# A change to a kernel

A Trainium2 kernel in raw Bass. Each change is traced through the code before it is run; then its result is given, and at the end why.

## The inputs

From the reference program:

~~~python
kernel_name = 'mk_sandwich_d1_jaxref_r4_07a4d1'
_drawn_inputs = setup_inputs
def setup_inputs(seed: int=0):
    np.random.seed(seed)
    _w = jnp.asarray
    def _L0_attn_setup():
        import jax, jax.numpy as jnp
        import numpy as np
        from jax import lax
        BLOCK_LEN = 128
        NEG_INF = -1000000000.0
        key = jax.random.key(seed)
        ks = jax.random.split(key, 8)
        N, L, Dm = (2, 2048, 1024)
        W, H, dh = (256, 16, 64)
        s = lambda fan: 1.0 / np.sqrt(fan)
        return {'inputs': jax.random.normal(ks[0], (N, L, Dm), jnp.float32), 'conv_w': jax.random.normal(ks[1], (3, Dm, 3 * W), jnp.float32) * s(3 * Dm), 'conv_b': jnp.zeros((3 * W,), jnp.float32), 'wq': jax.random.normal(ks[2], (W, H, dh), jnp.float32) * s(W), 'bq': jnp.zeros((H, dh), jnp.float32), 'wk': jax.random.normal(ks[3], (W, H, dh), jnp.float32) * s(W), 'bk': jnp.zeros((H, dh), jnp.float32), 'wv': jax.random.normal(ks[4], (W, H, dh), jnp.float32) * s(W), 'bv': jnp.zeros((H, dh), jnp.float32), 'wo': jax.random.normal(ks[5], (H, dh, W), jnp.float32) * s(H * dh), 'bo': jnp.zeros((W,), jnp.float32), 'proj_w': jax.random.normal(ks[6], (W, Dm), jnp.float32) * s(W), 'proj_b': jnp.zeros((Dm,), jnp.float32)}
    _L0_attn_in = _L0_attn_setup()
    def _L0_ffn_setup():
        import jax, jax.numpy as jnp
        import numpy as np
        LORA_R = 16
        SCALE = 16.0 / np.sqrt(16.0)
        NUM_EXPERTS = 4
        TOP_K = 2
        IN_F = 1024
        OUT_F = 1024
        key = jax.random.key(seed)
        k_x, k_a, k_b, k_r = jax.random.split(key, 4)
        x = jax.random.normal(k_x, (2, 512, IN_F), dtype=jnp.float32)
        A = jax.random.normal(k_a, (NUM_EXPERTS, LORA_R, IN_F), dtype=jnp.float32) * (1.0 / np.sqrt(IN_F))
        B = jax.random.normal(k_b, (NUM_EXPERTS, OUT_F, LORA_R), dtype=jnp.float32) * 0.02
        Wr = jax.random.normal(k_r, (NUM_EXPERTS, IN_F), dtype=jnp.float32) * 0.02
        return {'x': x, 'A': A, 'B': B, 'Wr': Wr}
    _L0_ffn_in = _L0_ffn_setup()
    _d = {'L0_attn_inputs': _L0_attn_in['inputs'], 'L0_attn_conv_w': _L0_attn_in['conv_w'], 'L0_attn_conv_b': _L0_attn_in['conv_b'], 'L0_attn_wq': _L0_attn_in['wq'], 'L0_attn_bq': _L0_attn_in['bq'], 'L0_attn_wk': _L0_attn_in['wk'], 'L0_attn_bk': _L0_attn_in['bk'], 'L0_attn_wv': _L0_attn_in['wv'], 'L0_attn_bv': _L0_attn_in['bv'], 'L0_attn_wo': _L0_attn_in['wo'], 'L0_attn_bo': _L0_attn_in['bo'], 'L0_attn_proj_w': _L0_attn_in['proj_w'], 'L0_attn_proj_b': _L0_attn_in['proj_b'], 'L0_ffn_A': _L0_ffn_in['A'], 'L0_ffn_B': _L0_ffn_in['B'], 'L0_ffn_Wr': _L0_ffn_in['Wr']}
    _x0 = _d['L0_attn_inputs']
    _d['L0_attn_inputs'] = jax.random.normal(jax.random.fold_in(jax.random.key(seed), 1), (4, 512, 1024), dtype=_x0.dtype)
    del _x0
    return _d
def setup_inputs(seed=0):
    import zlib
    import numpy as np
    out = dict(_drawn_inputs(seed))
    spreads = {'L0_attn_conv_b': (0.0, 0.1),
     'L0_attn_bq': (0.0, 0.1),
     'L0_attn_bk': (0.0, 0.1),
     'L0_attn_bv': (0.0, 0.1),
     'L0_attn_bo': (0.0, 0.1),
     'L0_attn_proj_b': (0.0, 0.1)}
    factors = {}
    for name, (base, spread) in spreads.items():
        noise = np.random.default_rng([zlib.crc32(name.encode()), seed]).standard_normal(out[name].shape)
        drawn = base * np.exp(spread * noise) if base else spread * noise
        out[name] = jnp.asarray(drawn.astype(out[name].dtype))
    for name, factor in factors.items():
        out[name] = (out[name] * factor).astype(out[name].dtype)
    return out
~~~

## The kernel

This version passes the check below. Parts that the changes do not touch are left out, as marked.

~~~python
import concourse.bass as bass
from concourse import mybir
from contextlib import ExitStack
F32 = mybir.dt.float32
I32 = mybir.dt.int32
F32R = mybir.dt.float32r
ALU = mybir.AluOpType
ACT = mybir.ActivationFunctionType
AX = mybir.AxisListType
P = 128
NB, L, D = 4, 512, 1024
TB = L // P
# ... lines 13 to 16 left out
C_ORDER = [4, 5, 0, 1, 2, 3]
TAPS = 3
FILT = 4
J_ORDER = [0, 3, 1, 2]
L2 = L // 2
H, DH = 16, 64
HP = H // 2
E, R = 4, 16
ER = E * R
LORA_SCALE = 16.0 / 16.0 ** 0.5
TOP_K = 2
EPS = 1e-5
GUESS = float(0x5F3759DF - 2 ** 31 - 2 ** 22)
NEWTON_STEPS = 3
QK_SCALE = 1.0 / DH ** 0.5
NEG_INF = -1e9 / QK_SCALE
CHUNK = 512
HALF = CHUNK // P
HALVES = KD // HALF
SLOTS = FILT * HALVES
ALL = NC * SLOTS
# ... lines 38 to 43 stand in the diff
STATS_ON_ACT = 1
SIDE = [
    (9, "project_out", ("side", "turn") * 2), (10, "norm2", 0, TB), (12, "add_norm2", 0, 1), (13, "add_norm2", 1, 1),
    (14, "add_norm2", 2, 1), (14, "lora_turn", 0), (15, "add_norm2", 3, 1), (16, "x1_stats", 0, 1), (16, "lora_mid", 0),
    (16, "lora_turn", 1), (17, "x1_stats", 1, 1), (18, "x1_stats", 2, 1), (18, "lora_mid", 1), (18, "lora_turn", 2),
    (19, "x1_stats", 3, 1), (20, "norm3", 0, TB), (20, "lora_mid", 2), (20, "lora_turn", 3), (21, "mid_out", 0), (21, "mid_out", 1),
    (22, "lora_mid", 3), (23, "mid_out", 2), (23, "mid_out", 3), (24, "gates", 0, TB), (27, "turn_mid", 0, TB),
    (28, "lora_out", 0, 2, ("side", "turn"), True), (30, "delta_keep", 0, 2), (31, "lora_out", 2, 2), (33, "norm4", 0, TB),
    (36, "out_shift", 0, 2), (37, "out_shift", 2, 2), (37, "out_scale", 0, 2), (38, "out_scale", 2, 2), (39, "store", 0, 2),
    (41, "store", 2, 2),
]
TAIL = [
    ("project_out", ("side", "side", "stream", "stream")), ("norm2", 0, TB), ("warm", "norm2", 22),
    ("add_norm2", 0, 1), ("lora_turn", 0), ("add_norm2", 1, 1), ("lora_turn", 1), ("lora_mid", 0), ("x1_stats", 0, 1),
    ("add_norm2", 2, 1), ("lora_turn", 2), ("lora_mid", 1), ("x1_stats", 1, 1), ("add_norm2", 3, 1), ("lora_turn", 3), ("lora_mid", 2),
    ("x1_stats", 2, 1), ("x1_stats", 3, 1), ("lora_mid", 3), ("norm3", 0, TB), ("mid_out", 0), ("mid_out", 1), ("mid_out", 2),
    ("mid_out", 3), ("warm", "gates", 16), ("gates", 0, TB), ("turn_mid", 0, TB),
    ("lora_out", 0, TB, ("v", "stream", "side", "turn")), ("norm4", 0, TB),
    ("out_shift", 1, 1), ("out_shift", 2, 1), ("out_shift", 3, 1), ("out_scale", 0, TB), ("store", 1, 1), ("out_shift", 0, 1), ("store", 0, 1),
    ("store", 2, 2),
]
# ... lines 65 to 71 stand in the diff
        return [(j, half) for half in range(HALVES) for j in J_ORDER]
    if b == 0:
        return [(j, half) for j in J_ORDER for half in range(HALVES)]
    return [(j, half) for two in ((0, 1), (3, 2)) for half in range(HALVES) for j in two]
def side(b):
    if b < 0:
        return {28 + 2 * t: [("load_x", (1, t))] for t in range(TB)}
    plan = {}
    for s, stage, *args in SIDE:
        plan.setdefault(s, []).append((stage, (b, *args)))
    return plan
def chunk_names():
    names = []
    def conv_names(b, a, z):
        for s in range(a, z):
            names.append(("conv", b, C_ORDER[s // SLOTS], *slot_order(b, s // SLOTS)[s % SLOTS]))
            for stage, args in side(b - 1).get(s, []):
                if stage == "project_out":
                    names.extend(("proj", b - 1, n, kt) for n in range(2) for kt in range(KW))
    done = 0
    for b in range(NB):
        conv_names(b, done, ALL)
        done = 0
        names.extend(("v", b, 0, kt) for kt in range(KW))
        for i in range(HP + LAG):
            if i >= LAG:
                names.append(("wo", b, i - LAG))
            if i < HP:
                names.append(("qk", b, i))
            if i == 0:
                names.extend(("v", b, 1, kt) for kt in range(KW))
            if b + 1 < NB and i in FILL:
                conv_names(b + 1, done, done + FILL[i])
                done += FILL[i]
    names.extend(("proj", NB - 1, n, kt) for n in range(2) for kt in range(KW))
    return names
CHUNKS = chunk_names()
NUMBER = {name: k for k, name in enumerate(CHUNKS)}
def is_summed(name):
# ... lines 111 to 118 stand in the diff
WHOLE = [k for k in range(len(CHUNKS)) if is_whole(k)]
LOADED = [k for k, name in enumerate(CHUNKS) if not is_summed(name) and not is_whole(k)]
KEPT = {}
for k, name in enumerate(CHUNKS):
    if comes_again(name):
# ... lines 124 to 133 stand in the diff
class Plan:
    def __init__(self):
        self.stages, self.known = [], set()
        self.clock, self.pending = 0, []
        self.turns = {"stream": [], "v": [], "turn": [], "side": []}
        self.bank, self.drain = {}, {}
        self.kept = self.loaded = self.brought = self.split = self.added = 0
        self.over = []
        self.later_splits = None
        self.make()
    def put(self, *stage):
        self.stages.append(stage)
        self.known.add(stage)
    def at(self, name):
        return [s[1:] for s in self.stages if s[0] == name]
    def later(self, ticks, step):
        self.pending.append((self.clock + ticks, step))
    def tick(self):
# ... lines 152 to 166 left out
    def load_chunks(self):
# ... lines 168 to 170 left out
        while self.loaded < len(LOADED):
            k, n = LOADED[self.loaded], self.loaded
            name = CHUNKS[k]
            if n >= RAW_SLOTS and ("split", LOADED[n - RAW_SLOTS]) not in self.known:
                break
            if n >= RAW_SLOTS and CHUNKS[LOADED[n - RAW_SLOTS]][:2] == ("conv", 0):
                _, _, c, _, half = CHUNKS[LOADED[n - RAW_SLOTS]]
                if ("sum", NUMBER["conv", 0, c, 3, half]) not in self.known:
                    break
            first = name[:2] == ("conv", 0) and name[3:] == (0, 0)
            if first and C_ORDER.index(name[2]) >= 2:
                before = C_ORDER[C_ORDER.index(name[2]) - 2]
                if ("sum", NUMBER["conv", 0, before, 2, HALVES - 1]) not in self.known:
                    break
            self.put("load", k)
            if first:
                self.put("load_tap1", name[2])
            self.loaded += 1
    def split_chunks(self, upto):
        self.load_chunks()
        while self.added <= min(upto + SUM_LEAD, len(CHUNKS) - 1):
            if CHUNKS[self.added][:2] == ("conv", 0):
                self.put("sum", self.added)
            self.added += 1
        while self.split <= min(upto, len(CHUNKS) - 1):
            k = self.split
            if k >= SPLIT_SLOTS and ("used", k - SPLIT_SLOTS) not in self.known:
                break
# ... lines 199 to 204 stand in the diff
        while upto + 1 < len(CHUNKS) and upto < k + {"conv": LEAD, "qk": QK_LEAD}.get(CHUNKS[upto + 1][0], SLOW_LEAD):
            upto += 1
        return upto
    def use_chunk(self, *name, over=True):
        k = NUMBER[name]
        if self.later_splits is None:
            self.split_chunks(self.ahead(k))
        else:
            self.later_splits = max(self.later_splits, self.ahead(k))
        lead = KEEP_LEAD if name[0] == "conv" and k >= HALF - 1 else 0
        while self.kept < len(KEEP) and KEEP[self.kept] <= k + lead:
            self.put("keep", KEEP[self.kept])
            self.kept += 1
        if over:
            self.over.append((k,))
            self.known.add(("used", k))
    def std(self, norm, b, t0, n):
# ... lines 222 to 225 left out
    def conv(self, b, turn, slot):
        c = C_ORDER[turn]
        if slot == 0 and turn == 1:
            self.drained(("conv", b), "stream")
        self.use_chunk("conv", b, c, *slot_order(b, turn)[slot])
        self.put("conv", b, turn, slot)
        if slot == SLOTS - 1:
# ... lines 233 to 240 left out
    def project_qk(self, b, h, j):
        self.use_chunk("qk", b, h, over=j == 1)
# ... lines 243 to 248 left out
    def turn_prob(self, b, h):
        for g in range(2):
            self.take(("turn_prob", b, h, g), "turn", "prob_t", b, h, g)
        self.put("turn_prob", b, h)
    def attend(self, b, h):
        self.take(("attend", b, h), "stream", "o_low", b, h)
        self.put("attend", b, h)
    def project_wo(self, b, h):
        if h == 0:
            self.drained(("project_wo", b), "side")
        self.use_chunk("wo", b, h)
        self.put("project_wo", b, h)
    def project_out(self, b, kinds=("side",) * TB):
        for t, kind in enumerate(kinds):
            for n in range(2):
                self.take(("project_out", b, t, n), kind, "attn_out", b, t, n)
                for kt in range(KW):
                    self.use_chunk("proj", b, n, kt, over=t == TB - 1)
# ... lines 267 to 284 left out
        for t, kind in zip(range(t0, t0 + n), kinds):
# ... lines 286 to 290 left out
    def conv_chunks(self, b, a, z):
        plan = side(b - 1)
        for s in range(a, z):
            self.tick()
            self.conv(b, s // SLOTS, s % SLOTS)
            for stage, args in plan.get(s, []):
                self.step(stage, *args)
            if b + 1 < NB:
                for t in LOAD_X.get(s, ()) if b else ():
# ... lines 300 to 302 left out
    def step(self, stage, *args):
# ... lines 304 to 307 left out
        if stage in steps:
            steps[stage](*args)
        else:
            self.put(stage, *args)
    def make(self):
        put = self.put
# ... lines 314 to 328 left out
        for kt in range(KD + 1):
# ... lines 330 to 342 left out
            if kt > HALF and kt < KD:
                self.conv(0, 0, kt - HALF - 1)
# ... lines 345 to 348 left out
        for b in range(NB):
# ... lines 350 to 360 left out
            for i in range(HP + LAG):
# ... lines 362 to 365 left out
                if values:
                    self.turn_prob(b, i - 2)
# ... lines 368 to 376 left out
                if head:
                    for part in range(2):
                        put("exp", b, i - 1, 0, part)
# ... lines 380 to 384 left out
                if head:
                    for part in range(2):
                        put("exp", b, i - 1, 1, part)
# ... lines 388 to 402 left out
                if values:
                    self.attend(b, i - 2)
# ... lines 405 to 423 left out
            put("finish_wo", b)
            for t in range(TB):
                put("load_residual", b, t)
        for stage, *args in TAIL:
            self.step(stage, NB - 1, *args)
        self.settle()
class Signal:
    def __init__(self, sem, events):
        self.sem, self.count, self.raised = sem, {e: i + 1 for i, e in enumerate(events)}, 0
# ... lines 433 to 440 left out
class Arrival:
    def __init__(self):
        self.total, self.value = {}, {}
    def expect(self, sem, *event):
        self.total[sem.name] = self.total.get(sem.name, 0) + 16
        self.value[event] = sem, self.total[sem.name]
    def __call__(self, *event):
        return self.value[event]
class Waits:
    def __init__(self, engine):
        self.engine, self.seen = engine, {}
    def wait_ge(self, sem, value):
        if self.seen.get(sem.name, 0) < value:
            self.engine.wait_ge(sem, value)
            self.seen[sem.name] = value
def build(nc, x, conv_w, wq, wk, wv, wo, proj_w, biases, proj_b, aw, b_t, out):
    with ExitStack() as ctx:
        def sb(name, shape, dt=F32):
            return ctx.enter_context(nc.sbuf_tensor(name, shape, dt))
        def sem(name):
            return ctx.enter_context(nc.semaphore(name))
# ... lines 462 to 470 left out
        raw_slots = [sb(f"raw{i}", [P, CHUNK]) for i in range(RAW_SLOTS)]
        w_pair = [sb(f"w_pair{i}", [P, 2, CHUNK], F32R) for i in range(SPLIT_SLOTS)]
# ... lines 473 to 482 left out
        prob = sb("prob", [P, 2, TB, P])
# ... lines 484 to 505 left out
        stats = sb("stats", [P, TB, 2, nc.vector.BN_STATS_DIM])
        varh = sb("varh", [P, TB])
        newton = sb("newton", [P, TB])
        above = sb("above", [P, TB, E, E])
        tied = sb("tied", [P, TB, E, E])
        before = sb("before", [P, TB, E, E])
        rank = sb("rank", [P, TB, E])
        gtop = sb("gtop", [P, TB])
        gexp = sb("gexp", [P, TB, E])
        gate = sb("gate", [P, TB, E])
        gsum = sb("gsum", [P, TB])
        first_sums = sb("first_sums", [P, 2])
        lora_in = sb("lora_in", [P, TB, ER + E])
        mid, logits = lora_in[:, :, 0:ER], lora_in[:, :, ER:ER + E]
        aw_sum = sb("aw_sum", [P, ER + E])
        aw_shift = sb("aw_shift", [P, TB, ER + E])
        mid2, mid_t = (tile[:, :].rearrange("p (t n) -> p t n", t=TB) for tile in (o_lo, o_hi))
        bank = [ctx.enter_context(nc.psum_tensor(f"bank{i}", [P, 512], F32)) for i in range(8)]
# ... lines 524 to 529 stand in the diff
        mixes = conv_out[:, 0:P].rearrange("p (j n) -> p j n", j=2)
        def first_inner(kt):
            kind, i, _ = plan.bank["mix_inner", kt]
            return banks_of[kind][i][:, :].rearrange("p (j n) -> p j n", j=2)
        def first_outer(kt):
            return filt[:, 2 * (kt % 2):2 * (kt % 2) + 2, :]
        def conv_places(b, turn):
            outer_bank, inner_bank = conv_banks[turn % 2]
            if b == 0 and turn == 0:
                return outer_bank, inner_bank, banks_of["side"][1], banks_of["side"][0]
            return outer_bank, inner_bank, inner_bank, outer_bank
        def raw_of(k):
            if k in SUMMED:
                return sums[SUMMED.index(k) % SUMS]
            return raw_slots[LOADED.index(k) % RAW_SLOTS]
        def width_of(k):
            return KW * P if CHUNKS[k][0] == "wo" else CHUNK
        def back(size, b, i, by):
# ... lines 548 to 556 left out
        scored = Signal(sem("scored"), heads("scores"))
        prob_turned = Signal(sem("prob_turned"), heads("turn_prob"))
        attended = Signal(sem("attended"), heads("attend"))
        wo_first = Signal(sem("wo_first"), at("finish_wo"))
# ... lines 561 to 575 left out
        exp_done = Signal(sem("exp_done"), [s[:3] for s in at("exp") if s[3] == 1])
        prob_t_full = Signal(sem("prob_t_full"), heads("turn_prob"))
        o_high = Signal(sem("o_high"), at("attend"))
        po_high = Signal(sem("po_high"), [(b, m) for (b,) in at("finish_wo") for m in range(KW)])
# ... lines 580 to 597 left out
        filters = [CHUNKS[k][2:] + (k,) for (k,) in at("sum")]
        outer_full = Signal(sem("outer_full"), [(c, half) for c, j, half, k in filters if j == 3])
        sum_full = Signal(sem("sum_full"), [(k,) for c, j, half, k in filters if j in (1, 2)])
# ... lines 601 to 611 left out
        po_low_done = Signal(sem("po_low_done"), [(b, m) for (b,) in at("finish_wo") for m in range(KW)])
# ... lines 613 to 621 left out
        lora_low = Signal(sem("lora_low"), [(i,) for i in range(2)])
        ident_steps = Signal(sem("ident_steps"), [("zero",), ("full",)])
        mask_steps = Signal(sem("mask_steps"), [("zero",), ("full",)])
        ones_done = Signal(sem("ones_done"), at("constants"))
        mix_steps = Signal(sem("mix_steps"), [(j, i) for i in range(3) for j in range(2)])
        outer_filtered = Signal(sem("outer_filtered"), at("filter_outer"))
        pad_done = Signal(sem("pad_done"), [(i, col) for i in range(2) for col in (0, L + 1)])
        before_steps = Signal(sem("before_steps"), [(i,) for i in range(E)])
        filt_pool = Signal(sem("filt_pool"), at("filter_x"))
        x_scaled_pool = Signal(sem("x_scaled_pool"), [s for s in at("scale_x") if s[0]])
        split_low_pool = Signal(sem("split_low_pool"), [(k,) for (k,) in at("split") if not low_on_dve(k)])
        m12_summed = Signal(sem("m12_summed"), [s + (i,) for s in at("conv_out") for i in range(2)])
        prob_full_pool = Signal(sem("prob_full_pool"), [s for s in at("normalise") if s[2] == 0])
        s_raw = [sem(f"s_raw{i}") for i in range(RAW_SLOTS)]
        s_work = [sem(f"s_work{t}") for t in range(TB)]
        s_out = [sem(f"s_out{t}") for t in range(TB)]
        s_tap1 = [[sem(f"s_tap1_{i}_{h}") for h in range(HALVES)] for i in range(2)]
        s_small, s_lora, s_aw = sem("s_small"), sem("s_lora"), sem("s_aw")
# ... lines 640 to 649 stand in the diff
                for _ in range(2 if CHUNKS[a[0]][0] == "qk" else 1):
                    raw_full.expect(s_raw[LOADED.index(a[0]) % RAW_SLOTS], a[0])
            elif stage == "load_tap1":
                for half in range(HALVES):
                    tap1_full.expect(s_tap1[C_ORDER.index(a[0]) % 2][half], a[0], half)
            elif stage == "load_x":
                work_full.expect(s_work[a[1]], "x", *a)
            elif stage == "load_residual":
                work_full.expect(s_work[a[1]], "residual", *a)
            elif stage == "store":
                for t in range(a[1], a[1] + a[2]):
                    stored.expect(s_out[t], a[0], t)
        first_scaled = lambda t, half: first_scaled_dve(t, half) if t >= TB // 2 else x_scaled_act(t, half)
        prob_full = lambda b, h, g: prob_full_dve(b, h, g) if g else prob_full_pool(b, h, g)
        split_low = lambda k: split_low_dve(k) if low_on_dve(k) else split_low_pool(k)
        raw_ready = lambda k: sum_full(k) if k in SUMMED else raw_full(k)
        conv_done = lambda b, turn: chunk_used(NUMBER["conv", b, C_ORDER[turn], J_ORDER[-1], HALVES - 1])
        mid_place = lambda b, t: (*plan.bank["lora_mid", b, t - t % 2][:2], t % 2 * 256)
        ones = o_lo[:, 0:P].bitcast(F32)
        v_full = lambda b, n, t: v_part(b, n, t) if t < TB - 1 else chunk_used(NUMBER["v", b, n, KW - 1])
        qk_done = lambda b, h, j: chunk_used(NUMBER["qk", b, h]) if j else q_part(b, h)
        wo_done = lambda b, h: chunk_used(NUMBER["wo", b, h])
        proj_done = lambda b, t, n: proj_part(b, t, n) if t < TB - 1 else chunk_used(NUMBER["proj", b, n, KW - 1])
        c_turn = lambda c: C_ORDER.index(c)
# ... lines 674 to 683 left out
        def tensor_program(pe):
# ... lines 685 to 693 left out
            def use_chunk(*name):
                k = NUMBER[name]
                if is_whole(k):
                    w.wait_ge(*whole_full(k))
# ... lines 698 to 705 left out
            def turn_x(b, kt):
                w.wait_ge(*ident_steps("full"))
# ... lines 708 to 722 left out
            def conv(b, turn, slot):
                c = C_ORDER[turn]
                j, half = slot_order(b, turn)[slot]
                outer_bank, inner_bank, m2_bank, m3_bank = conv_places(b, turn)
                if slot == 0 and turn >= 2:
                    w.wait_ge(*conv_added(b, turn - 2))
                elif slot == 0 and turn == 1:
                    drained(("conv", b))
                elif slot == 0 and b:
# ... lines 732 to 734 left out
                k, wh, wl = use_chunk("conv", b, c, j, half)
# ... lines 736 to 756 left out
            def project_qk(b, h, j):
                if h == 0:
                    w.wait_ge(*conv_added(b, NC - 1))
                k, wh, wl = use_chunk("qk", b, h)
# ... lines 761 to 785 left out
            def turn_prob(b, h):
                for g in range(2):
                    dst = take(("turn_prob", b, h, g))
# ... lines 789 to 792 left out
            def attend(b, h):
                acc = take(("attend", b, h))
# ... lines 795 to 804 left out
            def project_wo(b, h):
                if h == 0:
                    drained(("project_wo", b))
                k, wh, wl = use_chunk("wo", b, h)
# ... lines 809 to 822 left out
            def project_out(b, t, n):
                acc = take(("project_out", b, t, n))
                toks = slice(t * P, (t + 1) * P)
                for kt in range(KW):
                    k, wh, wl = use_chunk("proj", b, n, kt)
# ... lines 828 to 872 left out
            run = {
                "turn_x": turn_x, "mix_inner": mix_inner, "set_up": set_up, "conv": conv, "project_v": project_v, "project_qk": project_qk, "scores": scores,
                "turn_prob": turn_prob, "attend": attend, "project_wo": project_wo, "project_out": project_out,
# ... lines 876 to 878 left out
            for stage, *args in stages:
                if stage in run:
                    run[stage](*args)
        def scalar_program(act):
# ... lines 883 to 904 left out
            def copy_x(b, kt):
# ... lines 906 to 908 left out
                elif b:
# ... lines 910 to 923 left out
            def split(k):
# ... lines 925 to 927 left out
                if k - SPLIT_SLOTS in KEPT.values():
                    w.wait_ge(*pair_kept(k - SPLIT_SLOTS))
                w.wait_ge(*raw_ready(k))
                act.activation(w_hi[k % SPLIT_SLOTS][:, 0:n], raw_of(k)[:, 0:n], ACT.Copy).then_inc(*split_high.now(k))
            def lora_weights():
                w.wait_ge(s_lora, 4 * 16)
                for i, src in enumerate(lora_raw):
                    act.activation(lora_b[0][:, i * 512:(i + 1) * 512], src[:, :], ACT.Copy).then_inc(*lora_high.now(i))
            def conv_out_(b, turn):
# ... lines 937 to 940 left out
                elif b:
# ... lines 942 to 945 left out
                    ins = act.activation(m12, inner_bank[:, :].rearrange("p (j n) -> p j n", j=2), ACT.Copy, scale=0.5)
                else:
                    act.activation(m12[:, 0, :], inner_bank[:, 0:L2], ACT.Copy, scale=0.5)
                    ins = act.activation(m12[:, 1, :], m2_bank[:, L2:L], ACT.Copy, scale=0.5)
                ins.then_inc(*m12_out.now(b, turn))
            def conv_split(b, turn):
                c = C_ORDER[turn]
                if b and c < 2 * KW:
                    w.wait_ge(*qk_done(b - 1, HP - 1, 1))
                elif b:
                    w.wait_ge(*v_full(b - 1, 1, TB - 1))
                w.wait_ge(*conv_added(b, turn))
                act.activation(c_hi[:, c, :], conv_out, ACT.Copy).then_inc(*c_high.now(b, turn))
            def project_v(b, n, t):
                kind, i, _ = plan.bank["project_v", b, n, t]
                w.wait_ge(*v_full(b, n, t))
                if b:
# ... lines 963 to 968 stand in the diff
                    if h:
                        w.wait_ge(*attended(b, h - 1, g))
                    act.activation(prob_t[:, g, :], banks_of[kind][i][:, :], ACT.Copy).then_inc(*prob_t_full.now(b, h, g))
            def exp(b, h, g, part):
                w.wait_ge(*ntop_done(b, h, g))
                for t in range(part * TB // 2, (part + 1) * TB // 2):
                    ins = act.activation(prob[:, g, t, :], prob[:, g, t, :], ACT.Exp, bias=ntop[:, g, t:t + 1], scale=QK_SCALE,
                                         accum_out=total[:, g, t:t + 1])
                if part:
                    ins.then_inc(*exp_done.now(b, h, g))
            def attend(b, h):
                kind, i, _ = plan.bank["attend", b, h]
                if h and o_pair(b, h) is not last_o:
                    w.wait_ge(*wo_done(b, h - 1))
                w.wait_ge(*attended(b, h, 1))
                act.activation(o_pair(b, h)[0], banks_of[kind][i][:, :], ACT.Identity, bias=head_bias(2, h)).then_inc(*o_high.now(b, h))
            def finish_wo(b):
# ... lines 986 to 988 left out
            def lora_turn(b, t):
                for half in range(2):
# ... lines 991 to 995 left out
                    elif t:
# ... lines 997 to 1007 left out
                               ACT.Copy).then_inc(*mid_t_full.now(b, t0, n))
            def delta_keep(b, t0, n):
                for t in range(t0, t0 + n):
                    for j in range(2):
                        kind, i, _ = plan.bank["lora_out", b, t, j]
                        w.wait_ge(*stats_done("ln4", b, t, j))
                        act.activation(y[t][:, j * 512:(j + 1) * 512], banks_of[kind][i][:, :], ACT.Copy).then_inc(*delta_kept.now(b, t, j))
            def out_shift(b, t0, n):
                _, _, nmr = norms["ln4"]
                for t in range(t0, t0 + n):
                    w.wait_ge(*norm_done("ln4", b, t))
                    if shifts_late(b, t):
                        w.wait_ge(*ln4_added(b, t, 1))
                    tile = y[t] if shifts_late(b, t) else work[t][:, :]
                    act.activation(tile, tile, ACT.Identity, bias=nmr[:, t:t + 1]).then_inc(*x1_shifted.now(b, t))
            def store(b, t0, n):
                for t in range(t0, t0 + n):
                    w.wait_ge(*ln4_added(b, t, 1))
# ... lines 1026 to 1031 stand in the diff
                w.wait_ge(*split_low(k))
                act.dma_start(kept_pairs[KEPT_AT[weights_of(CHUNKS[k])], :, :, 0:n], w_pair[i][:, :, 0:n].bitcast(F32)).then_inc(s_kept[i], 16)
# ... lines 1034 to 1040 stand in the diff
                if stage in run:
                    run[stage](*args)
        def vector_program(dve):
            w = Waits(dve)
            def std(norm, b, t0, n):
                mv, rr, nmr = norms[norm]
                ts = slice(t0, t0 + n)
                r, h, u = rr[:, ts], varh[:, ts], newton[:, ts]
                step = [0]
                def link(ins):
                    event = (norm, b, t0, n, step[0])
                    ins.then_inc(*std_steps.now(*event))
                    w.wait_ge(*std_steps(*event))
                    step[0] += 1
                by_act = [STATS_ON_ACT] if (norm, b) == ("ln1", 0) else []
                for t in range(t0, t0 + n):
                    if t in by_act:
                        w.wait_ge(*first_stats_steps(3))
                    elif norm in ("ln1", "ln3"):
# ... lines 1060 to 1098 left out
                                      ALU.subtract).then_inc(*f_low.now(b, kt))
                    return
                dve.tensor_tensor(f_lo[:, kt, :, :], filt[:, :, :], f_hi[:, kt, :, :].bitcast(F32),
                                  ALU.subtract).then_inc(*f_low.now(b, kt))
            def sum_(k):
                _, b, c, j, half = CHUNKS[k]
                cols = slice(half * CHUNK, (half + 1) * CHUNK)
                src = raw_of(k)
                if j == 3:
                    first = NUMBER["conv", 0, c, 0, half]
                    w.wait_ge(*raw_full(first))
                    w.wait_ge(*raw_full(k))
                    earlier = [s for s in SUMMED if s < k]
                    if earlier:
                        w.wait_ge(*sum_full(earlier[-1]))
                    dve.tensor_tensor(outer[:, cols], raw_of(first)[:, :], src[:, :], ALU.add).then_inc(*outer_full.now(c, half))
                elif j in (1, 2):
                    s = SUMMED.index(k)
# ... lines 1117 to 1122 stand in the diff
                                      ALU.add if j == 1 else ALU.subtract).then_inc(*sum_full.now(k))
            def split(k):
                if low_on_dve(k):
                    n = width_of(k)
                    hi, lo = w_hi[k % SPLIT_SLOTS][:, 0:n], w_lo[k % SPLIT_SLOTS][:, 0:n]
                    w.wait_ge(*split_high(k))
                    dve.tensor_tensor(lo, raw_of(k)[:, 0:n], hi.bitcast(F32), ALU.subtract).then_inc(*split_low_dve.now(k))
            def lora_weights():
                for i, src in enumerate(lora_raw):
                    hi, lo = (half[:, i * 512:(i + 1) * 512] for half in lora_b)
                    w.wait_ge(*lora_high(i))
                    dve.tensor_tensor(lo, src[:, :], hi.bitcast(F32), ALU.subtract).then_inc(*lora_low.now(i))
            def set_up():
                w.wait_ge(s_small, 2 * 16)
                w.wait_ge(*mask_steps("full"))
                w.wait_ge(*before_steps(E - 1))
            def conv_add(b, turn):
                c = C_ORDER[turn]
# ... lines 1141 to 1143 left out
                elif b:
                    w.wait_ge(*prob_turned(b - 1, HP - 1, 1))
                w.wait_ge(s_small, 2 * 16)
                w.wait_ge(*m12_summed(b, turn, 0))
                dve.scalar_tensor_tensor(out=conv_out[:, 0:L:2], in0=outer_bank[:, 0:L2], scalar=conv_bias(c),
                                         in1=m12_sums[:, 0, :], op0=ALU.add, op1=ALU.add).then_inc(*even_out.now(b, turn))
                w.wait_ge(*m12_summed(b, turn, 1))
                dve.scalar_tensor_tensor(out=conv_out[:, 1:L:2], in0=m12_sums[:, 1, :], scalar=conv_bias(c),
                                         in1=m3_bank[:, L2:L], op0=ALU.add, op1=ALU.subtract).then_inc(*conv_added.now(b, turn))
            def conv_split(b, turn):
                c = C_ORDER[turn]
                w.wait_ge(*c_high(b, turn))
                dve.tensor_tensor(c_lo[:, c, :], conv_out, c_hi[:, c, :].bitcast(F32), ALU.subtract).then_inc(*c_low.now(b, turn))
            def project_qk(b, h, j):
                kind, i, _ = plan.bank["project_qk", b, h, j]
                dst, out = (k_t, k_out) if j else (q_t, q_out)
                w.wait_ge(*qk_done(b, h, j))
                if h:
# ... lines 1162 to 1167 stand in the diff
                        w.wait_ge(*prob_turned(b, h - 1, g))
                    for t in range(TB):
                        ins = dve.tensor_tensor_reduce(prob[:, g, t, :], score_banks[g][:, t * P:(t + 1) * P], mask[:, :], 1.0, NEG_INF * 4,
                                                       ALU.add, ALU.max, top[:, g, t:t + 1])
                    ins.then_inc(*masked.now(b, h, g))
                    w.wait_ge(*masked(b, h, g))
                    dve.tensor_scalar(ntop[:, g, :], top[:, g, :], -QK_SCALE, None, ALU.mult).then_inc(*ntop_done.now(b, h, g))
            def normalise(b, h, g):
                w.wait_ge(*exp_done(b, h, g))
                dve.reciprocal(rtotal[:, g, :], total[:, g, :]).then_inc(*rtotal_done.now(b, h, g))
                if g:
                    w.wait_ge(*rtotal_done(b, h, g))
                    dve.tensor_tensor(prob[:, g, :, :], prob[:, g, :, :],
                                      rtotal[:, g, :].rearrange("p (t o) -> p t o", o=1).broadcast_to([P, TB, P]),
                                      ALU.mult).then_inc(*prob_full_dve.now(b, h, g))
            def o_low(b, h):
                kind, i, _ = plan.bank["attend", b, h]
                w.wait_ge(*o_high(b, h))
# ... lines 1186 to 1188 left out
            def finish_wo(b):
# ... lines 1190 to 1283 left out
            run = {
# ... lines 1285 to 1287 left out
                "finish_wo": finish_wo, "proj_bias": proj_bias, "add_norm2": add_norm2, "x1_stats": x1_stats, "mid_out": mid_out,
                "gates": gates, "lora_out": lora_out, "out_scale": out_scale, "aw_sum": sum_aw,
            }
            for stage, *args in stages:
                if stage in run:
                    run[stage](*args)
        def gpsimd_program(pool):
            w = Waits(pool)
            def constants():
# ... lines 1297 to 1299 left out
                pool.affine_select(out=ident[:, :], in_=ident[:, :], compare_op=ALU.not_equal, fill=1.0,
                                   base=0, pattern=[[-1, P]], channel_multiplier=1).then_inc(*ident_steps.now("full"))
                w.wait_ge(*mask_steps("zero"))
                pool.affine_select(out=mask[:, :], in_=mask[:, :], compare_op=ALU.is_ge, fill=NEG_INF,
                                   base=0, pattern=[[-1, P]], channel_multiplier=1).then_inc(*mask_steps.now("full"))
# ... lines 1305 to 1345 left out
            def split(k):
                if not low_on_dve(k):
# ... lines 1348 to 1350 left out
                    pool.tensor_tensor(lo, raw_of(k)[:, 0:n], hi.bitcast(F32), ALU.subtract).then_inc(*split_low_pool.now(k))
            def conv_out_(b, turn):
# ... lines 1353 to 1355 left out
                for i, op in enumerate((ALU.add, ALU.subtract)):
# ... lines 1357 to 1366 left out
            for stage, *args in stages:
                if stage in run:
                    run[stage](*args)
        def sync_program(sp):
            w = Waits(sp)
# ... lines 1372 to 1376 left out
            def bring(k):
                i, n, first = k % SPLIT_SLOTS, width_of(k), KEPT[weights_of(CHUNKS[k])]
                w.wait_ge(*chunk_used(k - SPLIT_SLOTS))
                if k - SPLIT_SLOTS in KEPT.values():
                    w.wait_ge(*pair_kept(k - SPLIT_SLOTS))
                w.wait_ge(*pair_kept(first))
                sp.dma_start(w_pair[i][:, :, 0:n].bitcast(F32), kept_pairs[KEPT_AT[weights_of(CHUNKS[k])], :, :, 0:n]).then_inc(s_whole[i], 16)
            def load(k):
                name = CHUNKS[k]
                n = LOADED.index(k)
                if n == 0:
                    for t in range(TB - 1):
                        w.wait_ge(*work_full("x", 0, t))
                slot, full = raw_slots[n % RAW_SLOTS], s_raw[n % RAW_SLOTS]
                if n >= RAW_SLOTS:
                    earlier = LOADED[n - RAW_SLOTS]
                    w.wait_ge(*split_high(earlier))
                    w.wait_ge(*split_low(earlier))
                    if CHUNKS[earlier][:2] == ("conv", 0):
                        _, _, c, j, half = CHUNKS[earlier]
                        w.wait_ge(*outer_full(c, half))
# ... lines 1398 to 1404 stand in the diff
                elif name[0] == "v":
                    _, b, half, kt = name
                    sp.dma_start(slot[:, :], wv[kt * P:(kt + 1) * P, half * 512:(half + 1) * 512]).then_inc(full, 16)
                elif name[0] == "proj":
                    _, b, half, kt = name
                    sp.dma_start(slot[:, :], proj_w[kt * P:(kt + 1) * P, half * 512:(half + 1) * 512]).then_inc(full, 16)
                elif name[0] == "wo":
                    sp.dma_start(slot[:, 0:KW * P], wo[name[2] * P:(name[2] + 1) * P, :]).then_inc(full, 16)
                else:
                    for j, weights in enumerate((wq, wk)):
                        sp.dma_start(by_tile[:, j * KW:(j + 1) * KW, :], columns_of(weights, name[2] * P, P)).then_inc(full, 16)
            def load_tap1(c):
                i = c_turn(c) % 2
                if c_turn(c) >= 2:
                    w.wait_ge(*sum_full(NUMBER["conv", 0, C_ORDER[c_turn(c) - 2], 2, HALVES - 1]))
                for half in range(HALVES):
                    sp.dma_start(tap1[i][:, half * CHUNK:(half + 1) * CHUNK].rearrange("p (k n) -> p k n", k=HALF),
                                 tap_half(1, c, half)).then_inc(s_tap1[i][half], 16)
            def load_x(b, t):
                if b >= 2:
                    w.wait_ge(*ln4_added(b - 2, t, 1))
                elif b:
                    w.wait_ge(*x_turned(0, KD - 1))
                sp.dma_start(work[t][:, :], x[b * TB + t]).then_inc(s_work[t], 16)
            def load_residual(b, t):
# ... lines 1430 to 1433 left out
                sp.dma_start(work[t][:, :], x[b * TB + t]).then_inc(s_work[t], 16)
            def load_aw():
                sp.dma_start(aw_sb[:, :, :], aw.rearrange("(k p) n -> p k n", p=P)).then_inc(s_aw, 16)
            def setup():
                sp.dma_start(bias[:, :], biases).then_inc(s_small, 16)
                sp.dma_start(projb[:, :], proj_b).then_inc(s_small, 16)
                for rows in (slice(0, ER), slice(ER, 2 * ER)):
                    for i, half in enumerate(lora_raw):
                        sp.dma_start(half[rows, :], b_t[:, i * 512:(i + 1) * 512]).then_inc(s_lora, 16)
# ... lines 1443 to 1446 left out
            for stage, *args in stages:
                if stage in run:
                    run[stage](*args)
# ... lines 1450 to 1457 left out
def kernel(**inputs):
# ... lines 1459 to 1464 left out
    arrays = {
# ... lines 1466 to 1470 left out
        "wo": flat(g["wo"], H * DH, W),
# ... lines 1472 to 1478 left out
    aps = {n: nc.dram_tensor(n, a.shape, mybir.dt.from_np(a.dtype), kind="ExternalInput").ap() for n, a in arrays.items()}
    out = nc.dram_tensor("out", (NB * TB, P, D), F32, kind="ExternalOutput").ap()
# ... lines 1481 to 1483 left out
~~~

## The check

Each version is built for the chip and then run in the instruction-level simulator with its race detector on. The run must end, and the outputs must be finite and agree with the reference within bounds. A version can fail by a data race, a semaphore race, a deadlock, NaN or inf, wrong values, a read of memory that it has not written, or a refusal by the build. The simulator fills memory that was never written with NaN and refuses most reads of bytes that still belong to an earlier tile.

## Change 1, to the kernel above

~~~diff
--- before.py
+++ after.py
@@ -38,6 +38,7 @@
 RAW_SLOTS, SPLIT_SLOTS = 4, 7
 SUM_LEAD = 1
 SUMS = 3
+SUMS_AGAIN = 4
 LOW_ON_DVE_FIRST = {1, 2, 5, 8, 11, 12, 15, 19, 20, 21, 23, 25, 29, 35, 36, 37, 40, 42, 46, 47}
 LEAD, SLOW_LEAD, QK_LEAD, KEEP_LEAD = 5, 3, 2, 2
 LAG = 3
@@ -65,7 +66,7 @@
 WARM = {HP: 5}
 FILL = {HP: 2, HP + 1: 3, HP + 2: 3}
 TURN_X = {1: 0, 2: 1, 3: 2, 4: 3, 5: 4, 6: 5, 7: 6, 8: 7}
-LOAD_X = {41: (0,), 43: (1,), 45: (2,), 46: (3,)}
+LOAD_X = {39: (0,), 41: (1,), 43: (2,), 45: (3,)}
 X_STATS = {46: (0,)}
 def slot_order(b, turn):
     if b == 0 and turn == 0:
@@ -111,8 +112,10 @@
     return name[0] == "conv" and name[1] == 0 and name[3] in (1, 2)
 def weights_of(name):
     return name[:1] + name[2:]
+def sum_again(name):
+    return name[0] == "conv" and name[3] in (1, 2) and C_ORDER.index(name[2]) >= SUMS_AGAIN
 def comes_again(name):
-    return name[0] in ("qk", "wo", "proj") or name[0] == "conv" and name[3] in (1, 2)
+    return name[0] in ("qk", "wo", "proj") or name[0] == "conv" and name[3] in (1, 2) and not sum_again(name)
 def is_whole(k):
     return comes_again(CHUNKS[k]) and CHUNKS[k][1] > 0
 SUMMED = [k for k, name in enumerate(CHUNKS) if is_summed(name)]
@@ -124,10 +127,12 @@
         KEPT.setdefault(weights_of(name), k)
 KEEP = list(KEPT.values())
 KEPT_AT = {weights: i for i, weights in enumerate(KEPT)}
+KEPT_SUMS = [k for k in SUMMED if sum_again(CHUNKS[k])]
+KEPT_SUM_AT = {weights_of(CHUNKS[k]): i for i, k in enumerate(KEPT_SUMS)}
 def low_on_dve(k):
     name = CHUNKS[k]
     if name[:2] != ("conv", 0):
-        return name[:2] == ("v", 0)
+        return name[:2] == ("v", 0) or sum_again(name) and name[3] == 1
     _, b, c, j, half = name
     turn = C_ORDER.index(c)
     return turn * SLOTS + slot_order(b, turn).index((j, half)) in LOW_ON_DVE_FIRST
@@ -199,6 +204,8 @@
             self.split += 1
             if not is_whole(k):
                 self.put("split", k)
+            if k in KEPT_SUMS:
+                self.put("keep_sum", k)
             self.load_chunks()
     def ahead(self, k):
         upto = k
@@ -524,6 +531,7 @@
         score_banks, wo_banks = bank[2:4], bank[6:8]
         conv_banks = [bank[2:4], bank[0:2]]
         banks_of = {"stream": bank[0:2], "v": bank[2:4], "turn": bank[4:6], "side": bank[6:8]}
+        kept_sums = nc.dram_tensor("kept_sums", (len(KEPT_SUMS), P, CHUNK), F32, kind="Internal").ap()
         kept_pairs = nc.dram_tensor("kept_pairs", (len(KEPT), P, 2, CHUNK), F32, kind="Internal").ap()
         plan = Plan()
         stages, at = plan.stages, plan.at
@@ -640,10 +648,13 @@
         s_whole = [sem(f"s_whole{i}") for i in range(SPLIT_SLOTS)]
         s_kept = [sem(f"s_kept{i}") for i in range(SPLIT_SLOTS)]
         raw_full, work_full, stored, tap1_full = Arrival(), Arrival(), Arrival(), Arrival()
-        whole_full, pair_kept = Arrival(), Arrival()
+        s_sum_kept = [sem(f"s_sum_kept{i}") for i in range(SUMS)]
+        whole_full, pair_kept, sum_kept = Arrival(), Arrival(), Arrival()
         for stage, *a in stages:
             if stage == "bring":
                 whole_full.expect(s_whole[a[0] % SPLIT_SLOTS], a[0])
+            elif stage == "keep_sum":
+                sum_kept.expect(s_sum_kept[SUMMED.index(a[0]) % SUMS], a[0])
             elif stage == "keep":
                 pair_kept.expect(s_kept[a[0] % SPLIT_SLOTS], a[0])
             elif stage == "load":
@@ -963,6 +974,9 @@
                     w.wait_ge(*stored(b - 1, t))
                 act.activation(v[:, t, n * 512:(n + 1) * 512], banks_of[kind][i][:, :], ACT.Copy).then_inc(*v_out.now(b, n, t))
             def turn_prob(b, h):
+                if (b, h) == (0, 0):
+                    for k in KEPT_SUMS[-SUMS:]:
+                        w.wait_ge(*sum_kept(k))
                 for g in range(2):
                     kind, i, _ = plan.bank["turn_prob", b, h, g]
                     w.wait_ge(*prob_turned(b, h, g))
@@ -1026,6 +1040,10 @@
                     if shifts_late(b, t):
                         w.wait_ge(*x1_shifted(b, t))
                     act.dma_start(out[b * TB + t], y[t]).then_inc(s_out[t], 16)
+            def keep_sum(k):
+                w.wait_ge(*sum_full(k))
+                act.dma_start(kept_sums[KEPT_SUM_AT[weights_of(CHUNKS[k])]],
+                              raw_of(k)).then_inc(s_sum_kept[SUMMED.index(k) % SUMS], 16)
             def keep(k):
                 i, n = k % SPLIT_SLOTS, width_of(k)
                 w.wait_ge(*split_high(k))
@@ -1034,7 +1052,7 @@
             run = {
                 "first_stats": first_stats, "first_scale": first_scale, "small_on_act": small_on_act, "copy_x": copy_x, "inner_hi": inner_hi, "x_hi": x_hi, "split": split,
                 "lora_weights": lora_weights, "conv_out": conv_out_, "conv_split": conv_split, "project_v": project_v,
-                "turn_prob": turn_prob, "exp": exp, "attend": attend, "finish_wo": finish_wo, "keep": keep, "store": store,
+                "turn_prob": turn_prob, "exp": exp, "attend": attend, "finish_wo": finish_wo, "keep": keep, "keep_sum": keep_sum, "store": store,
                 "lora_turn": lora_turn, "gates": gates, "turn_mid": turn_mid, "delta_keep": delta_keep, "out_shift": out_shift,
             }
             for stage, *args in stages:
@@ -1117,6 +1135,8 @@
                     if s >= SUMS:
                         w.wait_ge(*split_high(SUMMED[s - SUMS]))
                         w.wait_ge(*split_low(SUMMED[s - SUMS]))
+                        if SUMMED[s - SUMS] in KEPT_SUMS:
+                            w.wait_ge(*sum_kept(SUMMED[s - SUMS]))
                     w.wait_ge(*outer_full(c, half))
                     w.wait_ge(*tap1_full(c, half))
                     dve.tensor_tensor(src, outer[:, cols], tap1[c_turn(c) % 2][:, cols],
@@ -1162,6 +1182,9 @@
                     w.wait_ge(*scored(b, h - 1, 1))
                 dve.tensor_scalar(dst[:, :], banks_of[kind][i][:, :], head_bias(j, h), None, ALU.add).then_inc(*out.now(b, h))
             def scores(b, h):
+                if (b, h) == (0, 0):
+                    for k in KEPT_SUMS[-SUMS:]:
+                        w.wait_ge(*sum_kept(k))
                 for g in range(2):
                     w.wait_ge(*scored(b, h, g))
                     if h:
@@ -1398,7 +1421,11 @@
                 by_tile = slot[:, :].rearrange("p (k n) -> p k n", k=HALF)
                 if name[0] == "conv":
                     _, b, c, j, half = name
-                    if j == 0:
+                    if j in (1, 2):
+                        at_first = KEPT_SUM_AT[weights_of(name)]
+                        w.wait_ge(*sum_kept(KEPT_SUMS[at_first]))
+                        sp.dma_start(slot[:, :], kept_sums[at_first]).then_inc(full, 16)
+                    elif j == 0:
                         sp.dma_start(by_tile, tap_half(0, c, half)).then_inc(full, 16)
                     else:
                         sp.dma_start(by_tile, tap_half(2, c, half)).then_inc(full, 16)
~~~

### Trace

1. Hunks in order.
 - `SUMS_AGAIN = 4` is new.
 - `LOAD_X` moves to slots 39, 41, 43, 45.
 - `sum_again` is new, and `comes_again` excludes what it names. This alters `is_whole`, `WHOLE`, `LOADED`, `KEPT`, `KEEP`.
 - `KEPT_SUMS` and `KEPT_SUM_AT` are new, and `low_on_dve` gains a clause.
 - `split_chunks` puts stage `keep_sum`.
 - DRAM tensor `kept_sums` is added, with three semaphores `s_sum_kept` and Arrival `sum_kept`.
 - Waits are added in ACT `turn_prob`, DVE `sum_` and DVE `scores`.
 - ACT gains `keep_sum` and its `run` entry. SP `load` gains a branch for `j in (1, 2)`.

2. Sets. `C_ORDER = [4, 5, 0, 1, 2, 3]`, so index 4 or more means c = 2 and 3. `SUMMED` holds batch 0, taps 1 and 2: 6 turns x 4 = 24 entries. Turns 4 and 5 are entries 16 to 23, so `KEPT_SUMS` has 8 entries. Slots `% SUMS` are 1,2,0,1,2,0,1,2. For b = 1 to 3 those chunks are neither summed nor whole, so they enter `LOADED`; c = 4,5,0,1 stay whole. `sum_again` tests `name[0] == "conv"` first, so a "qk" or "wo" name never reaches `name[3]`. The index maps are consistent.

3. Is the new DMA legal? `act.dma_start(kept_sums[...], raw_of(k))` writes a [128, 512] F32 slice. For k in `SUMMED`, `raw_of` returns `sums[...]`, whose definition is left out. The DVE line `dve.tensor_tensor(src, outer[:, cols], ...)` already passes it unsliced against a [128, 512] operand, and `raw_of(k)[:, 0:n]` shows it is two-dimensional. A plain copy from the ACT queue fits what the Trainium skill states in DMA: Bandwidth & Descriptors: hardware generation serves plain copies from SP and ACT.

4. Can a sum slot be overwritten while the DMA reads it? Entry 16 (slot 1): ACT waits `sum_full(16)` and issues the DMA. Entry 19 on DVE has s - SUMS = 16, and `if SUMMED[s - SUMS] in KEPT_SUMS` waits `sum_kept` at 16. Entry 22 waits for 19 at 32. Entries 16 to 18 look back at 13 to 15, which are not kept and need only the two old split waits. Entries 21, 22, 23 have no later sum; they occupy slots 0, 1, 2.

5. Who writes those bytes afterwards? The added waits sit before the first writes under the names `prob` (DVE `scores(0,0)`) and `prob_t` (ACT `turn_prob(0,0)`), which suggests that the sums are views of those tiles; the aliasing lines are left out. `KEPT_SUMS[-SUMS:]` is entries 21, 22, 23, one per slot, with values 32, 48, 48 (slot 0: 18, 21; slot 1: 16, 19, 22; slot 2: 17, 20, 23). Both engines wait for all three, before any of their stores there. `exp` and `normalise` on `prob` come after `masked`. On the printed writers no overlap remains.

6. Can two DMAs on one `s_sum_kept` semaphore mix? The DMA of entry 19 follows `sum_full(19)`, and DVE makes that sum only after waiting for entry 16's full 16. One DMA per semaphore is in flight. The same holds for `s_raw`: `load` waits `split_high(earlier)` and `split_low(earlier)` before refilling, and the ACT split had waited for arrival.

7. Does the DVE wait on `sum_kept` cycle? `split_chunks` puts `split` k, then `keep_sum` k, back to back, and `keep_sum` needs only `sum_full(k)`, which that split already needed through `raw_ready`. DVE already waits `split_high` of the same entry. Any schedule that satisfies the old wait lets ACT reach the DMA, which then ends without DVE. No cycle follows.

8. Does SP stall on the reload? `load(k)` for (1, 2, 1, 0) waits `sum_kept` of the batch 0 chunk. The conv chunks taken during batch 0's heads number 2+3+3 = 8, all turn 0; turns 4 and 5 come later, and `LOADED` runs four ahead. The keep stage is well earlier in the list. The wait also makes the DRAM store land before the read, which the same skill page requires.

9. Split slots. A reloaded chunk k uses pair k % 7. `split` on ACT has the `pair_kept` wait when `k - SPLIT_SLOTS in KEPT.values()`; its lines before that are left out, but the planner gates on `("used", k - SPLIT_SLOTS)`. The batch 0 versions of c = 2, 3 taps 1, 2 are no longer in `KEPT`, so no `keep` is issued and no `pair_kept` event is requested for them. `bring` waits `chunk_used(k - SPLIT_SLOTS)` whether its predecessor was split or brought. Tap 1 lows go to DVE through `split_low_dve`, tap 2 lows to Pool; `split_low`, the DVE body and the Pool filter share `low_on_dve`. The DVE signal's event list is left out.

10. Planner progress. Load n needs the split of `LOADED[n-4]`; that is known whenever split n is reached, since splits run in chunk order. Batch 0 indices in `LOADED` up to the conv are unchanged, so the extra conv 0 conditions meet the same names.

11. `LOAD_X`. In conv(b), b at least 1, slot 39 loads x for b+1, t = 0 into `work[0]`, waiting `ln4_added(b - 1, 0, 1)`. `out_scale` for tokens 0,1 stands at 37 and for 2,3 at 38, both earlier in the list; t = 3 at 45 is after 38. `x_stats` at 46 for t = 0 follows. `store` reads `y[t]`, not `work`, and `out_shift` on `work[t]` precedes the scale. SP waits only on an earlier stage, and the wait itself is unchanged, so moving two slots forward breaks no order.

12. Values. The reload brings the exact F32 sum, and the high Copy and low subtraction repeat the batch 0 computation. The operands equal what the kept pairs held, so accuracy should not move. `kept_sums` rows are all written (8 keeps) before any read.

13. Weighing. No fault is found on the printed lines. The riskiest access is the ACT DMA reading `sums` while DVE or ACT reuses the bytes. Sum reuse is closed by `w.wait_ge(*sum_kept(SUMMED[s - SUMS]))`, and attention by the waits on `KEPT_SUMS[-SUMS:]`. What remains open is the unprinted aliasing of `sums`: another early writer would give a data race. The forecast is that it passes.

Verdict before the run: it passes the check (chance of passing: 86 in 100).

### Result

The version passed the check. It also gave the right result on a Trainium2 chip.

## Why change 1 passed

A near version failed with a data race:

~~~text
RaceCondition: Single-core race (core 0)
WRITE(prob) without proper synchronization with prior op READ(prob) that updates s_sum_kept2 to 48, but this WRITE only waited on s_sum_kept2 >= 32. The prior op is SDMA packets on HWDGE queue of Activation (qActDynamicHW) engines 0,1,2,3,4,5,6,7,8,9,10,11,12,13,14,15 (#23 on engine 0).
Prior Instruction I-5973 : ACT DMACopy out=[dt.float32@kept_sums_set+458752:[[512, 128], [1, 512]]] in=[dt.float32@prob_set+512:[[1024, 128], [1, 512]]] queue=qActDynamicHW mode=Copy oob_is_err=True cce_op=AluOpType.bypass single_packet=False ant_dge_precooked=True  update:S[s_sum_kept2]+=16
[cut]
~~~

From that version to this one:

~~~diff
--- before.py
+++ after.py
@@ -975,4 +975,7 @@
                 act.activation(v[:, t, n * 512:(n + 1) * 512], banks_of[kind][i][:, :], ACT.Copy).then_inc(*v_out.now(b, n, t))
             def turn_prob(b, h):
+                if (b, h) == (0, 0):
+                    for k in KEPT_SUMS[-SUMS:]:
+                        w.wait_ge(*sum_kept(k))
                 for g in range(2):
                     kind, i, _ = plan.bank["turn_prob", b, h, g]
@@ -1180,4 +1183,7 @@
                 dve.tensor_scalar(dst[:, :], banks_of[kind][i][:, :], head_bias(j, h), None, ALU.add).then_inc(*out.now(b, h))
             def scores(b, h):
+                if (b, h) == (0, 0):
+                    for k in KEPT_SUMS[-SUMS:]:
+                        w.wait_ge(*sum_kept(k))
                 for g in range(2):
                     w.wait_ge(*scored(b, h, g))
~~~

The riskiest place is the last kept sums in slots that no later `sum_` reuses. `keep_sum` only issues its DMA on the ACT queue; the DMA is still reading when later instructions run.

The message shows the alias that the left-out lines hide. The source is `prob_set+512` with row step 1024, so the sum occupies the second half of each `prob` row, the bytes of `prob[:, 1, :, :]`. The destination offset 458752 is 7 x 65536 elements, so this is the eighth kept sum, entry 23. Its slot is 23 % 3 = 2, and entries 17, 20 and 23 bring `s_sum_kept2` to 16, 32 and 48.

In the near version DVE had waited only for entry 20, in `sum_`, at 32. The writer is cut from the message; likely it is the `tensor_tensor_reduce` of `scores(0, 0)` with g = 1, the first printed writer of those bytes after the sums. The new lines in `scores`, over `KEPT_SUMS[-SUMS:]`, ask for 32, 48 and 48 on semaphores 0, 1 and 2 before that store. The rule behind the message: an engine's write must be ordered after the completion of the DMA that reads the bytes. The Trainium skill's DMA page agrees that only the completion count shows that a DMA has ended.

The trace in hindsight. Step 5 decided it. Its counts hold: entries 21, 22, 23 reach 32, 48, 48. It rested on left-out aliasing lines; the message confirms the alias for slot 2 in `prob`, and the places of slots 0 and 1 stay unprinted.

Step 11 is false in "moving two slots forward": t = 0, 1, 2 move by two (41 to 39, 43 to 41, 45 to 43), but t = 3 moves by one, 46 to 45. The conclusion stands, since 45 is still after `out_scale` at 38.

Step 6 is too wide in "The same holds for `s_raw`": for a "qk" chunk `load` issues two DMAs on one `s_raw` semaphore. That is harmless, since `raw_full` expects both and the wait is for their full sum.

Steps 3 and 9 leaned on left-out lines. The message shows the [128, 512] source and the pass settles the build. The pass also answers the open event list of `split_low_dve`.

To carry over. When a DMA is added that reads a scratch slot sharing bytes with a later tile, check the last user of every slot: the wait at slot reuse covers only earlier entries, so an engine's write to the next tile must be ordered after the final DMA's completion.
